# A change to a kernel

A Trainium2 kernel in Tile. Each change is traced through the code before it is run; then its result is given, and at the end why.

## The reference

~~~python
import numpy as np
import jax
import jax.numpy as jnp
def _softmax(x, axis=-1):
    return jax.nn.softmax(x, axis=axis)
def _gelu(x):
    return jax.nn.gelu(x, approximate=True)
def _silu(x):
    return jax.nn.silu(x)
def _sigmoid(x):
    return jax.nn.sigmoid(x)
def _layernorm(x, axis=-1, eps=1e-05):
    m = jnp.mean(x, axis=axis, keepdims=True)
    v = jnp.var(x, axis=axis, keepdims=True)
    return (x - m) / jnp.sqrt(v + eps)
def _scatter_add(tgt, idx, src, axis=0):
    return tgt.at[idx].add(src)
def _segment_sum(src, seg, n):
    return jax.ops.segment_sum(src, seg, n)
kernel_name = 'mk_recurrent_d1_jaxref_r4_bd9711'
def setup_inputs(seed: int=0):
    np.random.seed(seed)
    _w = jnp.asarray
    def _L0_attn_setup():
        import jax, jax.numpy as jnp
        import numpy as np
        BH = 32
        BW = 32
        key = jax.random.key(seed)
        k1, k2, k3, k4 = jax.random.split(key, 4)
        B, S, K, N = (2, 512, 1024, 1024)
        data = jax.random.normal(k1, (B, S, K), dtype=jnp.float32)
        weight = jax.random.normal(k2, (N, K), dtype=jnp.float32) * 0.02
        bias = jax.random.normal(k3, (N,), dtype=jnp.float32) * 0.02
        Nb, Kb = (N // BH, K // BW)
        block_on = jax.random.uniform(k4, (Nb, Kb)) < 0.3
        mask = jnp.repeat(jnp.repeat(block_on, BH, axis=0), BW, axis=1).astype(jnp.int32)
        return {'data': data, 'mask': mask, 'weight': weight, 'bias': bias}
    _L0_attn_in = _L0_attn_setup()
    def _L0_ffn_setup():
        import jax, jax.numpy as jnp
        import numpy as np
        import math
        B, S, IN, OUT = (4, 512, 1024, 1024)
        E, R, K = (8, 64, 128)
        SCALE = 64.0 / 64.0
        MULTIPLIER = 1.0
        key = jax.random.key(seed)
        ks = jax.random.split(key, 6)
        return {'x': jax.random.normal(ks[0], (B, S, IN), jnp.float32), 'W_org': jax.random.normal(ks[1], (OUT, IN), jnp.float32) * 0.02, 'lora_down': jax.random.normal(ks[2], (E, IN, R), jnp.float32) * 0.02, 'lora_up': jax.random.normal(ks[3], (E, R, OUT), jnp.float32) * 0.02, 'lora_keys': jax.random.normal(ks[4], (E, K), jnp.float32), 'Wq': jax.random.normal(ks[5], (K, IN), jnp.float32) * 0.02}
    _L0_ffn_in = _L0_ffn_setup()
    _d = {'L0_attn_data': _L0_attn_in['data'], 'L0_attn_mask': _L0_attn_in['mask'], 'L0_attn_weight': _L0_attn_in['weight'], 'L0_attn_bias': _L0_attn_in['bias'], 'L0_ffn_W_org': _L0_ffn_in['W_org'], 'L0_ffn_lora_down': _L0_ffn_in['lora_down'], 'L0_ffn_lora_up': _L0_ffn_in['lora_up'], 'L0_ffn_lora_keys': _L0_ffn_in['lora_keys'], 'L0_ffn_Wq': _L0_ffn_in['Wq']}
    _x0 = _d['L0_attn_data']
    _d['L0_attn_data'] = jax.random.normal(jax.random.fold_in(jax.random.key(seed), 1), (2, 1024, 1024), dtype=_x0.dtype)
    del _x0
    return _d
def reference(L0_attn_data, L0_attn_mask, L0_attn_weight, L0_attn_bias, L0_ffn_W_org, L0_ffn_lora_down, L0_ffn_lora_up, L0_ffn_lora_keys, L0_ffn_Wq):
    def _L0_attn_ref(data, mask, weight, bias):
        import jax, jax.numpy as jnp
        import numpy as np
        BH = 32
        BW = 32
        N, K = weight.shape
        Nb, Kb = (N // BH, K // BW)
        bm = mask.reshape(Nb, BH, Kb, BW).sum(axis=(1, 3)) > 0
        wb = weight.reshape(Nb, BH, Kb, BW) * bm[:, None, :, None].astype(weight.dtype)
        w = wb.reshape(N, K)
        out = jnp.einsum('bsk,nk->bsn', data, w) + bias
        return out
    def _L0_ffn_ref(x, W_org, lora_down, lora_up, lora_keys, Wq):
        import jax, jax.numpy as jnp
        import numpy as np
        import math
        B, S, IN, OUT = (4, 512, 1024, 1024)
        E, R, K = (8, 64, 128)
        SCALE = 64.0 / 64.0
        MULTIPLIER = 1.0
        base = jnp.einsum('bsi,oi->bso', x, W_org)
        q = jnp.einsum('bi,ki->bk', x.mean(axis=1), Wq)
        scores = jnp.einsum('bk,ek->be', q, lora_keys) / math.sqrt(K)
        coeffs = jax.nn.softmax(scores, axis=-1)
        h = jnp.einsum('bsi,eir->bser', x, lora_down)
        delta = jnp.einsum('be,bser,ero->bso', coeffs, h, lora_up)
        return base + delta * (SCALE * MULTIPLIER)
    x = L0_attn_data
    xn = _layernorm(x, axis=-1)
    s = _L0_attn_ref(xn, L0_attn_mask, L0_attn_weight, L0_attn_bias)
    g = _silu(_L0_ffn_ref(xn, L0_ffn_W_org, L0_ffn_lora_down, L0_ffn_lora_up, L0_ffn_lora_keys, L0_ffn_Wq))
    x = x + s * g
    return x
_drawn_inputs = setup_inputs
def setup_inputs(seed=0):
    import zlib
    import numpy as np
    out = dict(_drawn_inputs(seed))
    spreads = {}
    factors = {'L0_attn_bias': 8.0,
     'L0_ffn_lora_down': 8.0,
     'L0_ffn_lora_up': 8.0,
     'L0_ffn_lora_keys': 8.0,
     'L0_ffn_Wq': 8.0}
    for name, (base, spread) in spreads.items():
        noise = np.random.default_rng([zlib.crc32(name.encode()), seed]).standard_normal(out[name].shape)
        drawn = base * np.exp(spread * noise) if base else spread * noise
        out[name] = jnp.asarray(drawn.astype(out[name].dtype))
    for name, factor in factors.items():
        out[name] = (out[name] * factor).astype(out[name].dtype)
    return out
~~~

## The kernel

This version passes the check below.

~~~python
import math
from contextlib import ExitStack
import concourse.bass as bass
import concourse.tile as tile
from concourse import mybir
from concourse._compat import with_exitstack
from concourse.masks import make_identity
F32 = mybir.dt.float32
F32R = mybir.dt.float32r
BF16 = mybir.dt.bfloat16
I32 = mybir.dt.int32
AF = mybir.ActivationFunctionType
ALU = mybir.AluOpType
AX = mybir.AxisListType
P = 128
B = 2
S = 1024
D = 1024
NKT = D // P
NH = 512
NQ = 256
TPB = S // P
E_, R_, KQ = 8, 64, 128
EPS = 1e-5
NWARM = 13
NWARM2 = 8
@with_exitstack
def kernel_body(
    ctx: ExitStack,
    tc: tile.TileContext,
    x: bass.AP,
    xT: bass.AP,
    mask: bass.AP,
    wT: bass.AP,
    bias: bass.AP,
    worgT: bass.AP,
    down: bass.AP,
    up: bass.AP,
    keysT: bass.AP,
    wq: bass.AP,
    out: bass.AP,
):
    nc = tc.nc
    cpool = ctx.enter_context(tc.tile_pool(name="const", bufs=1))
    wpool = ctx.enter_context(tc.tile_pool(name="wslot", bufs=2))
    xpool = ctx.enter_context(tc.tile_pool(name="xg", bufs=2))
    cupool = ctx.enter_context(tc.tile_pool(name="cu", bufs=1))
    stash_p = ctx.enter_context(tc.tile_pool(name="stash", bufs=8))
    nat = ctx.enter_context(tc.tile_pool(name="nat", bufs=3))
    stage = ctx.enter_context(tc.tile_pool(name="stage", bufs=2))
    small = ctx.enter_context(tc.tile_pool(name="small", bufs=2))
    ps_acc = ctx.enter_context(tc.tile_pool(name="ps_acc", bufs=4, space=bass.MemoryType.PSUM))
    ps_w = ctx.enter_context(tc.tile_pool(name="ps_w", bufs=2, space=bass.MemoryType.PSUM))
    ps_s = ctx.enter_context(tc.tile_pool(name="ps_s", bufs=2, space=bass.MemoryType.PSUM))
    ident = cpool.tile([P, P], F32, name="ident")
    make_identity(nc, ident)
    ones_r = cpool.tile([P, P], F32R, name="ones_r")
    nc.vector.memset(ones_r.bitcast(F32), 1.0)
    inv_s = cpool.tile([P, P], F32R, name="inv_s")
    nc.vector.memset(inv_s.bitcast(F32), 1.0 / S)
    mhalf = cpool.tile([P, 1], F32, name="mhalf")
    nc.vector.memset(mhalf, -0.5)
    ebase = cpool.tile([P, E_], F32, name="ebase")
    nc.vector.memset(ebase, math.e)
    expand = cpool.tile([P, NKT * P], BF16, name="expand")
    nc.vector.memset(expand, 1.0)
    ex4 = expand.rearrange("p (kb i) -> p kb i", i=32)
    nc.gpsimd.affine_select(
        out=ex4, in_=ex4, compare_op=ALU.is_ge, fill=0.0, base=0,
        pattern=[[-4, 32], [0, 32]], channel_multiplier=1,
    )
    nc.gpsimd.affine_select(
        out=ex4, in_=ex4, compare_op=ALU.is_ge, fill=0.0, base=3,
        pattern=[[4, 32], [0, 32]], channel_multiplier=-1,
    )
    pick4 = cpool.tile([P, 4], F32, name="pick4")
    nc.vector.tensor_reduce(pick4, ident.rearrange("p (a j) -> p j a", j=4), AX.X, ALU.add)
    keys_sb = cpool.tile([P, E_], F32, name="keys_sb")
    bias_bc = cpool.tile([P, D], F32, name="bias_bc")
    wq_sb = cpool.tile([P, D], F32, name="wq_sb")
    m_sb = cpool.tile([P, NKT, 32], F32, name="m_sb")
    rstd = cpool.tile([P, B * TPB], F32, name="rstd")
    acc = [cpool.tile([P, D], F32, name=f"acc{b}", tag="acc") for b in range(B)]
    xg = {}
    negm = {}
    stat = {}
    def bn(t, xn, h):
        if t not in stat:
            stat[t] = small.tile([P, 2, 6], F32, name="st", bufs=4)
        nc.vector.bn_stats(stat[t][:, h, :], xn[:, h * NH : (h + 1) * NH])
    def rstd_of(t):
        mv = small.tile([P, 2], F32, name="mv", bufs=10)
        nc.vector.bn_aggr(mv, stat[t])
        ve = small.tile([P, 1], F32, name="ve", bufs=3)
        nc.vector.tensor_scalar(ve, mv[:, 1:2], EPS, None, ALU.add)
        nc.gpsimd.tensor_tensor(rstd[:, t : t + 1], ve, mhalf, ALU.pow)
        negm[t] = mv[:, 0:1]
    def shift_of(t):
        mr = small.tile([P, 1], F32, name="mr", bufs=3)
        nc.vector.tensor_scalar(mr, negm[t], rstd[:, t : t + 1], -1.0, ALU.mult, ALU.mult)
        stat[t] = mr
    def norm(t, src, dst):
        nc.scalar.activation(dst, src, AF.Identity, bias=stat[t], scale=rstd[:, t : t + 1])
    natural = {}
    def nat_stats(b, i):
        t = b * TPB + i
        xn = nat.tile([P, D], F32, name="xnat", tag="nat")
        nc.sync.dma_start(xn, x[t * P : (t + 1) * P, :])
        bn(t, xn, 0)
        bn(t, xn, 1)
        rstd_of(t)
        natural[t] = xn
    def nat_norm(b, i):
        t = b * TPB + i
        xn = natural[t]
        shift_of(t)
        norm(t, xn, acc[b] if i == 0 else xn)
    def nat_add(b, i):
        if i > 0:
            nc.vector.tensor_tensor(acc[b], acc[b], natural.pop(b * TPB + i), ALU.add)
    def group(b, g):
        if (b, g) not in xg:
            xg[(b, g)] = xpool.tile([P, NKT, 2, NH], F32R, name="xgrp", tag="xg")
        return xg[(b, g)]
    turned = {}
    def turn(key, src_cols):
        pool, tag = ((ps_s, "ps_s"), (ps_w, "psw"))[len(turned) % 2]
        pt = pool.tile([P, 4, P], F32, name="pt", tag=tag)
        for k in range(4):
            nc.tensor.transpose(pt[:, k, :], src_cols(k), ident)
        turned[key] = pt
    mean_ps = {}
    staged = {}
    def spread_means(b, g):
        dh = stage.tile([P, 4, P], F32R, name="dh", tag="st", bufs=6)
        dl = stage.tile([P, 4, P], F32R, name="dl", tag="st", bufs=6)
        for j in range(4):
            m = negm[b * TPB + 4 * g + j]
            nc.vector.tensor_scalar(dh[:, j, :], ident, m, None, ALU.mult)
            nc.vector.scalar_tensor_tensor(
                dl[:, j, :], ident, m, dh[:, j, :].bitcast(F32), ALU.mult, ALU.subtract
            )
        ps = ps_s.tile([P, NH], F32, name="mean_ps", tag="ps_s")
        nc.tensor.matmul(ps, lhsT=ones_r, rhs=dh.rearrange("p j t -> p (j t)"), start=True, stop=False)
        nc.tensor.matmul(ps, lhsT=ones_r, rhs=dl.rearrange("p j t -> p (j t)"), start=False, stop=True)
        mean_ps[(b, g)] = ps
    def xprep(b, g, kt):
        dst = group(b, g)
        t0 = b * S + g * NH
        st = stage.tile([P, NH], F32, name="xt", tag="st", bufs=6)
        nc.sync.dma_start(st, xT[kt * P : (kt + 1) * P, t0 : t0 + NH])
        nc.vector.tensor_tensor(st, st, mean_ps[(b, g)], ALU.subtract)
        nc.scalar.copy(dst[:, kt, 0, :], st)
        staged[("x", g, kt)] = st
    def xprep_lo(b, g, kt):
        st = staged.pop(("x", g, kt))
        dst = group(b, g)
        nc.vector.tensor_tensor(dst[:, kt, 1, :], st, dst[:, kt, 0, :].bitcast(F32), ALU.subtract)
    def xpreps(b, g, kts):
        for kt in kts:
            xprep(b, g, kt)
        for kt in kts:
            xprep_lo(b, g, kt)
    msum = {}
    spread = {}
    def mask_sum(qr, c, mt, eng, part=0):
        if qr not in msum:
            msum[qr] = small.tile([P, 2, 2], F32, name="s2")
        o = msum[qr][:, part, c : c + 1]
        if eng is nc.scalar:
            nc.scalar.activation(mt.bitcast(F32), mt, AF.Copy, accum_out=o)
        else:
            nc.vector.tensor_reduce(o, mt, AX.X, ALU.add)
    def mask_join(qr):
        m = msum[qr]
        nc.vector.tensor_tensor(m[:, 0, 1:2], m[:, 0, 1:2], m[:, 1, 1:2], ALU.add)
    def mask_spread(qr):
        r4 = small.tile([P, 2, 4], BF16, name="r4")
        nc.vector.scalar_tensor_tensor(
            r4, msum[qr][:, 0, :].unsqueeze(2).to_broadcast([P, 2, 4]), 0.0,
            pick4.unsqueeze(1).to_broadcast([P, 2, 4]), ALU.is_gt, ALU.mult,
        )
        spread[qr] = r4
    def mask_apply_mm(qr):
        r4 = spread[qr]
        mp = ps_s.tile([P, NKT, 8], F32, name="mp", tag="ps_s")
        for kt in range(NKT):
            nc.tensor.matmul(
                mp[:, kt, :], lhsT=expand[:, kt * P : (kt + 1) * P],
                rhs=r4.rearrange("p a b -> p (a b)"), start=True, stop=True,
            )
        spread[qr] = mp
    def mask_apply_cp(qr):
        nc.vector.tensor_copy(m_sb[:, :, 8 * qr : 8 * (qr + 1)], spread[qr])
    def mask_part(qr, c):
        mt = nat.tile([P, D], I32, name="mt", tag="nat")
        nc.sync.dma_start(mt, mask[2 * qr + c])
        mask_sum(qr, c, mt, nc.vector)
        if c == 1:
            mask_spread(qr)
            mask_apply_mm(qr)
            mask_apply_cp(qr)
    def new_slot():
        return wpool.tile([P, NKT, 2, NH], F32R, name="slot", tag="w")
    def s_mul(dst, h, kt):
        st = stage.tile([P, NH], F32, name="ws", tag="st", bufs=6)
        nc.sync.dma_start(st, wT[kt * P : (kt + 1) * P, h * NH : (h + 1) * NH])
        v = st.rearrange("p (b i) -> p b i", i=32)
        nc.vector.tensor_tensor(
            v, v, m_sb[:, kt, 16 * h : 16 * (h + 1)].unsqueeze(2).to_broadcast([P, 16, 32]), ALU.mult
        )
        nc.scalar.copy(dst[:, kt, 0, :], st)
        staged[("s", h, kt)] = st
    def s_lo(dst, h, kt):
        st = staged.pop(("s", h, kt))
        nc.vector.tensor_tensor(dst[:, kt, 1, :], st, dst[:, kt, 0, :].bitcast(F32), ALU.subtract)
    csel = {}
    def coeffs(b):
        def halves():
            hi = nat.tile([P, 2, NH], F32R, name="mh", tag="nat")
            lo = nat.tile([P, 2, NH], F32R, name="ml", tag="nat")
            nc.scalar.copy(hi, acc[b].rearrange("p (h n) -> p h n", h=2))
            nc.vector.tensor_tensor(lo, acc[b].rearrange("p (h n) -> p h n", h=2), hi.bitcast(F32), ALU.subtract)
            csel[b] = hi, lo
        def query():
            hi, lo = csel[b]
            qh = small.tile([P, 2], F32, name="qh")
            for h in range(2):
                mp = ps_s.tile([P, NH], F32, name="mxp", tag="ps_s")
                nc.tensor.matmul(mp, lhsT=inv_s, rhs=hi[:, h, :], start=True, stop=False)
                nc.tensor.matmul(mp, lhsT=inv_s, rhs=lo[:, h, :], start=False, stop=True)
                junk = stage.tile([P, NH], F32, name="junk", tag="g", bufs=2)
                nc.vector.scalar_tensor_tensor(
                    junk, mp, 1.0, wq_sb[:, h * NH : (h + 1) * NH], ALU.mult, ALU.mult, accum_out=qh[:, h : h + 1]
                )
            qb = small.tile([P, P], F32, name="qb", bufs=1)
            nc.vector.tensor_tensor(
                qb, qh[:, 0:1].to_broadcast([P, P]), qh[:, 1:2].to_broadcast([P, P]), ALU.add
            )
            csel[b] = qb
        def scores():
            sp = ps_s.tile([P, E_], F32, name="sp", tag="ps_s")
            nc.tensor.matmul(sp, lhsT=csel[b], rhs=keys_sb, start=True, stop=True)
            sc = small.tile([P, E_], F32, name="sc")
            nc.vector.tensor_scalar(sc, sp, 1.0 / math.sqrt(KQ), None, ALU.mult)
            mx = small.tile([P, 1], F32, name="mx")
            nc.vector.tensor_reduce(mx, sc, AX.X, ALU.max)
            nc.vector.tensor_scalar(sc, sc, mx, None, ALU.subtract)
            ex = small.tile([P, E_], F32, name="ex")
            nc.gpsimd.tensor_tensor(ex, ebase, sc, ALU.pow)
            csel[b] = ex
        def soft():
            ex = csel[b]
            sm = small.tile([P, 1], F32, name="sm")
            nc.vector.tensor_reduce(sm, ex, AX.X, ALU.add)
            rs = small.tile([P, 1], F32, name="rs")
            nc.vector.reciprocal(rs, sm)
            c = small.tile([P, 4], F32, name="c")
            e2 = ex.rearrange("p (j two) -> p two j", two=2)
            for h in range(2):
                q = slice(64 * h, 64 * (h + 1))
                nc.vector.tensor_scalar(c[q, :], e2[q, h, :], rs[q, :], None, ALU.mult)
            csel[b] = c
        return halves, query, scores, soft
    cu = {}
    def scale_up(b, h):
        t = cupool.tile([P, 4, 2, NH], F32R, name="cut", tag="cu")
        for c in range(4):
            st = stage.tile([P, NH], F32, name="us", tag="st", bufs=6)
            nc.sync.dma_start(st, up[c * P : (c + 1) * P, h * NH : (h + 1) * NH])
            s = csel[b][:, c : c + 1]
            hi = t[:, c, 0, :]
            nc.scalar.activation(hi, st, AF.Copy, scale=s)
            nc.vector.scalar_tensor_tensor(
                t[:, c, 1, :], st, s, hi.bitcast(F32), ALU.mult, ALU.subtract
            )
        cu[(b, h)] = t
    def y_prep(b, h, kt):
        ds = stage.tile([P, 4, P], F32, name="ds", tag="st", bufs=6)
        nc.sync.dma_start(ds, down[kt])
        ws = stage.tile([P, NH], F32, name="wo", tag="st", bufs=6)
        nc.sync.dma_start(ws, worgT[kt * P : (kt + 1) * P, h * NH : (h + 1) * NH])
        dhi = stage.tile([P, 4, P], F32R, name="dhi", bufs=2)
        dlo = stage.tile([P, 4, P], F32R, name="dlo", bufs=2)
        nc.scalar.copy(dhi, ds)
        nc.vector.tensor_tensor(dlo, ds, dhi.bitcast(F32), ALU.subtract)
        staged[(b, h, kt)] = dhi, dlo, ws
    def y_mul(b, h, kt):
        dhi, dlo, ws = staged[(b, h, kt)]
        u = cu[(b, h)]
        ps = ps_w.tile([P, NH], F32, name="psw", tag="psw")
        for c in range(4):
            nc.tensor.matmul(ps, lhsT=dhi[:, c, :], rhs=u[:, c, 0, :], start=c == 0, stop=False)
            nc.tensor.matmul(ps, lhsT=dhi[:, c, :], rhs=u[:, c, 1, :], start=False, stop=False)
            nc.tensor.matmul(ps, lhsT=dlo[:, c, :], rhs=u[:, c, 0, :], start=False, stop=c == 3)
        staged[(b, h, kt)] = ps, ws
    def y_sum(b, h, kt):
        ps, ws = staged[(b, h, kt)]
        nc.vector.tensor_tensor(ws, ws, ps, ALU.add)
    def y_hi(dst, b, h, kt):
        nc.scalar.copy(dst[:, kt, 0, :], staged[(b, h, kt)][1])
    def y_add(dst, b, h, kt):
        y_sum(b, h, kt)
        y_hi(dst, b, h, kt)
    def y_lo(dst, b, h, kt):
        ps, ws = staged.pop((b, h, kt))
        nc.vector.tensor_tensor(dst[:, kt, 1, :], ws, dst[:, kt, 0, :].bitcast(F32), ALU.subtract)
    def y_fin(dst, b, h, kt):
        y_add(dst, b, h, kt)
        y_lo(dst, b, h, kt)
    stash = {}
    def open_gemm(b, i, w, c0=0, n=NH):
        ps = ps_acc.tile([P, NH], F32, name="acc_ps", tag="acc_ps")[:, :n]
        g, j = divmod(i, 4)
        xs = xg[(b, g)]
        cols = slice(j * P, (j + 1) * P)
        wc = slice(c0, c0 + n)
        def part(k0, k1):
            for kt in range(k0, k1):
                nc.tensor.matmul(ps, lhsT=xs[:, kt, 0, cols], rhs=w[:, kt, 0, wc], start=kt == 0, stop=False)
                nc.tensor.matmul(ps, lhsT=xs[:, kt, 0, cols], rhs=w[:, kt, 1, wc], start=False, stop=False)
                nc.tensor.matmul(ps, lhsT=xs[:, kt, 1, cols], rhs=w[:, kt, 0, wc], start=False, stop=kt == NKT - 1)
        return ps, part
    def gemm(b, i, w, c0=0, n=NH):
        ps, part = open_gemm(b, i, w, c0, n)
        part(0, NKT)
        return ps
    def s_evac(o, ps, b, i, c0, n):
        if b == 0:
            nc.vector.tensor_tensor(o, ps, bias_bc[:, c0 : c0 + n], ALU.add)
        else:
            t = b * TPB + i
            nc.vector.scalar_tensor_tensor(
                o, ps, rstd[:, t : t + 1], bias_bc[:, c0 : c0 + n], ALU.mult, ALU.add
            )
    def y_evac(o, ps, b, i):
        t = b * TPB + i
        nc.scalar.activation(o, ps, AF.Silu, scale=1.0 if b == 0 else rstd[:, t : t + 1])
    def quarter_evac(i, qr, ps):
        if qr == 0:
            stash[(0, 0, i)] = stash_p.tile([P, NH], F32, name="stash", tag="stash")
        c0 = qr * NQ
        s_evac(stash[(0, 0, i)][:, c0 : c0 + NQ], ps, 0, i, c0, NQ)
    def tile_evac(kind, b, h, i, ps):
        mine = stash_p.tile([P, NH], F32, name="stash", tag="stash")
        if kind == "s":
            s_evac(mine, ps, b, i, h * NH, NH)
        else:
            y_evac(mine, ps, b, i)
        stash[(b, h, i)] = mine
    def final_evac(kind, b, h, i, ps, res):
        t = b * TPB + i
        mine = stage.tile([P, NH], F32, name="mine", tag="g", bufs=2)
        if kind == "s":
            s_evac(mine, ps, b, i, h * NH, NH)
        else:
            y_evac(mine, ps, b, i)
        nc.vector.tensor_tensor(mine, mine, stash[(b, h, i)], ALU.mult)
        nc.vector.tensor_tensor(res, res, mine, ALU.add)
        nc.sync.dma_start(out[t * P : (t + 1) * P, h * NH : (h + 1) * NH], res)
    def final_s_ahead(b, h, i, res):
        gate = stash[(b, h, i)]
        t = stage.tile([P, NH], F32, name="bg", tag="g", bufs=2)
        nc.vector.tensor_tensor(t, gate, bias_bc[:, h * NH : (h + 1) * NH], ALU.mult)
        nc.vector.tensor_tensor(res, res, t, ALU.add)
        nc.vector.tensor_scalar(gate, gate, rstd[:, b * TPB + i : b * TPB + i + 1], None, ALU.mult)
    def final_s(b, h, i, ps, res, c0=0, n=NH):
        t = b * TPB + i
        gate = stash[(b, h, i)]
        c = slice(c0, c0 + n)
        nc.vector.tensor_tensor(gate[:, c], ps, gate[:, c], ALU.mult)
        nc.vector.tensor_tensor(res[:, c], res[:, c], gate[:, c], ALU.add)
        nc.sync.dma_start(out[t * P : (t + 1) * P, h * NH + c0 : h * NH + c0 + n], res[:, c])
    pending = []
    def flush():
        while pending:
            pending.pop(0)()
    def phase(kind, b, h, w, final, jobs, last=False):
        for i in range(TPB):
            t = b * TPB + i
            if final:
                res = stage.tile([P, NH], F32, name="res", tag="res", bufs=3)
                nc.sync.dma_start(res, x[t * P : (t + 1) * P, h * NH : (h + 1) * NH])
            flush()
            if last and i == TPB - 1:
                final_s_ahead(b, h, i, res)
                for c0 in range(0, NH, NQ):
                    final_s(b, h, i, gemm(b, i, w, c0, NQ), res, c0, NQ)
                return
            ps = gemm(b, i, w)
            if final:
                pending.append(J(final_evac, kind, b, h, i, ps, res))
            else:
                pending.append(J(tile_evac, kind, b, h, i, ps))
            for job in jobs(i):
                job()
    J = lambda f, *a: (lambda: f(*a))
    s0 = new_slot()
    ramp = wpool.tile([P, 4, 2, D], F32, name="ramp", tag="w")
    mh = [ramp[:, q, :, :].bitcast(I32) for q in range(2)]
    wh = [ramp[:, 2 + q, :, :].rearrange("p a (k n) -> p (a k) n", n=NQ) for q in range(2)]
    xlate = cupool.tile([P, 4, D], F32, name="xlate", tag="cu")
    xr = [acc[0]] + [nat.tile([P, D], F32, name="xnat", tag="nat") for _ in range(3)]
    xr += [xlate[:, j, :] for j in range(4)]
    g0 = group(0, 0)
    g1 = group(0, 1)
    def x_load(i, parts=1):
        n = D // parts
        for h in range(parts):
            nc.sync.dma_start(xr[i][:, h * n : (h + 1) * n], x[i * P : (i + 1) * P, h * n : (h + 1) * n])
    def mask_load(q):
        for c in range(2):
            nc.sync.dma_start(mh[q][:, c, :], mask[2 * q + c])
    def w_load(q, k0):
        nc.sync.dma_start(
            wh[q][:, k0 : k0 + 4, :],
            wT[k0 * P : (k0 + 4) * P, q * NQ : (q + 1) * NQ].rearrange("(k p) n -> p k n", p=P),
        )
    def w_mul(q, k0, eng):
        v = wh[q][:, k0 : k0 + 2, :].rearrange("p k (b i) -> p k b i", i=32)
        eng.tensor_tensor(
            v, v, m_sb[:, k0 : k0 + 2, 8 * q : 8 * (q + 1)].unsqueeze(3).to_broadcast([P, 2, 8, 32]), ALU.mult
        )
    def w_hi(q, k0):
        nc.scalar.copy(s0[:, k0 : k0 + 2, 0, q * NQ : (q + 1) * NQ], wh[q][:, k0 : k0 + 2, :])
    def w_lo(q, k0, eng=nc.vector):
        c = slice(q * NQ, (q + 1) * NQ)
        eng.tensor_tensor(
            s0[:, k0 : k0 + 2, 1, c], wh[q][:, k0 : k0 + 2, :], s0[:, k0 : k0 + 2, 0, c].bitcast(F32), ALU.subtract
        )
    def x_turn(i, h):
        turn((i, h), lambda k: xr[i][:, (4 * h + k) * P : (4 * h + k + 1) * P])
    def x_hi(i, h):
        nc.scalar.copy(g0[:, 4 * h : 4 * h + 4, 0, i * P : (i + 1) * P], turned[(i, h)])
    def x_lo(i, h):
        c = slice(i * P, (i + 1) * P)
        nc.vector.tensor_tensor(
            g0[:, 4 * h : 4 * h + 4, 1, c], turned[(i, h)], g0[:, 4 * h : 4 * h + 4, 0, c].bitcast(F32), ALU.subtract
        )
    def x_stats(i, h):
        bn(i, xr[i], h)
    def x_norm(i, parts=1):
        n = D // parts
        for h in range(parts):
            v = xr[i][:, h * n : (h + 1) * n]
            nc.scalar.activation(v, v, AF.Identity, bias=stat[i], scale=rstd[:, i : i + 1])
    def late_turn(kt):
        turn(kt, lambda j: xlate[:, j, kt * P : (kt + 1) * P])
    def late_split(kt):
        pt = turned[kt].rearrange("p j t -> p (j t)")
        hi = g1[:, kt, 0, :]
        nc.scalar.copy(hi, pt)
        nc.vector.tensor_tensor(g1[:, kt, 1, :], pt, hi.bitcast(F32), ALU.subtract)
    def add_acc(i, eng):
        eng.tensor_tensor(acc[0], acc[0], xr[i], ALU.add)
    with tc.manual_schedule(engines={mybir.EngineType.PE, mybir.EngineType.DVE, mybir.EngineType.Activation, mybir.EngineType.Pool}):
        x_load(0, 2)
        x_load(1)
        mask_load(0)
        w_load(0, 0)
        w_load(0, 4)
        x_load(2)
        mask_load(1)
        x_load(3)
        w_load(1, 0)
        w_load(1, 4)
        nc.sync.dma_start(bias_bc, bias.partition_broadcast(P))
        for i in range(4, 8):
            x_load(i)
        nc.sync.dma_start(wq_sb, wq)
        nc.sync.dma_start(keys_sb, keysT)
        warm = ps_acc.tile([P, 4, P], F32, name="warm", tag="acc_ps")
        def warm_up(n):
            for _ in range(n):
                nc.tensor.matmul(
                    warm, lhsT=ones_r, rhs=ones_r.unsqueeze(1).to_broadcast([P, 4, P]), start=True, stop=True
                )
        warm_up(NWARM)
        x_stats(0, 0)
        x_stats(0, 1)
        rstd_of(0)
        shift_of(0)
        x_norm(0, 2)
        x_turn(0, 0)
        x_turn(0, 1)
        warm_up(NWARM2)
        x_stats(1, 0)
        x_stats(1, 1)
        rstd_of(1)
        mask_sum(0, 0, mh[0][:, 0, :], nc.vector)
        x_hi(0, 0)
        mask_sum(0, 1, mh[0][:, 1, NH:], nc.scalar, 1)
        mask_sum(0, 1, mh[0][:, 1, :NH], nc.vector)
        mask_join(0)
        mask_spread(0)
        shift_of(1)
        mask_apply_mm(0)
        warm_up(2)
        mask_apply_cp(0)
        x_hi(0, 1)
        x_norm(1, 2)
        w_mul(0, 0, nc.vector)
        w_mul(0, 2, nc.gpsimd)
        x_lo(0, 0)
        x_turn(1, 0)
        x_turn(1, 1)
        warm_up(2)
        w_hi(0, 0)
        w_lo(0, 0)
        w_hi(0, 2)
        p0, t0 = open_gemm(0, 0, s0, 0, NQ)
        p1, t1 = open_gemm(0, 1, s0, 0, NQ)
        t0(0, 2)
        w_lo(0, 2)
        t0(2, 4)
        x_hi(1, 0)
        x_lo(1, 0)
        w_mul(0, 4, nc.gpsimd)
        w_mul(0, 6, nc.gpsimd)
        t1(0, 4)
        x_lo(0, 1)
        w_hi(0, 4)
        x_hi(1, 1)
        x_stats(2, 0)
        x_stats(2, 1)
        w_lo(0, 4, nc.gpsimd)
        w_hi(0, 6)
        w_lo(0, 6, nc.gpsimd)
        rstd_of(2)
        mask_sum(1, 0, mh[1][:, 0, :], nc.scalar)
        t0(4, 8)
        x_lo(1, 1)
        shift_of(2)
        x_norm(2, 2)
        x_stats(3, 0)
        x_stats(3, 1)
        t1(4, 7)
        x_turn(2, 0)
        t1(7, 8)
        x_hi(2, 0)
        x_turn(2, 1)
        rstd_of(3)
        x_lo(2, 0)
        x_hi(2, 1)
        shift_of(3)
        x_norm(3, 2)
        x_lo(2, 1)
        mask_sum(1, 1, mh[1][:, 1, :], nc.vector)
        mask_spread(1)
        p2, t2 = open_gemm(0, 2, s0, 0, NQ)
        t2(0, 4)
        x_turn(3, 0)
        t2(4, 6)
        x_hi(3, 0)
        mask_apply_mm(1)
        t2(6, 8)
        x_turn(3, 1)
        x_lo(3, 0)
        x_hi(3, 1)
        mask_apply_cp(1)
        for k0 in range(0, 8, 2):
            w_mul(1, k0, nc.vector if k0 < 4 else nc.gpsimd)
        x_lo(3, 1)
        p3, t3 = open_gemm(0, 3, s0, 0, NQ)
        t3(0, 8)
        for k0 in range(0, 8, 2):
            w_hi(1, k0)
        w_lo(1, 0)
        quarter_evac(0, 0, p0)
        w_lo(1, 2)
        x_stats(4, 0)
        w_lo(1, 4, nc.gpsimd)
        w_lo(1, 6, nc.gpsimd)
        x_stats(4, 1)
        rstd_of(4)
        q0, u0 = open_gemm(0, 0, s0, NQ, NQ)
        u0(0, 8)
        quarter_evac(1, 0, p1)
        shift_of(4)
        x_norm(4)
        x_stats(5, 0)
        x_stats(5, 1)
        quarter_evac(2, 0, p2)
        x_stats(6, 0)
        rstd_of(5)
        x_stats(6, 1)
        q1, u1 = open_gemm(0, 1, s0, NQ, NQ)
        u1(0, 8)
        shift_of(5)
        x_norm(5)
        rstd_of(6)
        x_stats(7, 0)
        x_stats(7, 1)
        q2, u2 = open_gemm(0, 2, s0, NQ, NQ)
        u2(0, 8)
        quarter_evac(3, 0, p3)
        shift_of(6)
        x_norm(6)
        rstd_of(7)
        quarter_evac(0, 1, q0)
        shift_of(7)
        x_norm(7)
        for i in range(1, 5):
            add_acc(i, nc.gpsimd)
        q3, u3 = open_gemm(0, 3, s0, NQ, NQ)
        u3(0, 6)
        quarter_evac(1, 1, q1)
        for kt in range(3):
            late_turn(kt)
        late_split(0)
        u3(6, 8)
        late_turn(3)
        for kt in range(1, 5):
            late_split(kt)
            late_turn(3 + kt)
        quarter_evac(2, 1, q2)
        q4, u4 = open_gemm(0, 4, s0)
        u4(0, 2)
        for kt in range(5, 8):
            late_split(kt)
        u4(2, 8)
        quarter_evac(3, 1, q3)
        for i in range(5, 8):
            add_acc(i, nc.vector)
        halves, query, scores, soft = coeffs(0)
        y00 = new_slot()
        y_prep(0, 0, 0)
        halves()
        q5, u5 = open_gemm(0, 5, s0)
        u5(0, 8)
        tile_evac("s", 0, 0, 4, q4)
        q6, u6 = open_gemm(0, 6, s0)
        u6(0, 2)
        query()
        tile_evac("s", 0, 0, 5, q5)
        u6(2, 5)
        scores()
        soft()
        scale_up(0, 0)
        y_prep(0, 0, 1)
        u6(5, 8)
        tile_evac("s", 0, 0, 6, q6)
        q7, u7 = open_gemm(0, 7, s0)
        u7(0, 8)
        for k in range(NKT):
            y_mul(0, 0, k)
            if k == 0:
                tile_evac("s", 0, 0, 7, q7)
            y_sum(0, 0, k)
            if k + 2 < NKT:
                y_prep(0, 0, k + 2)
            y_hi(y00, 0, 0, k)
            y_lo(y00, 0, 0, k)
        def mix_jobs(dst, b, h, i):
            if i == 0:
                y_prep(b, h, 0)
            if i + 1 < NKT:
                y_prep(b, h, i + 1)
            y_mul(b, h, i)
            if i + 1 < NKT:
                pending.insert(0, J(y_add, dst, b, h, i))
                pending.append(J(y_lo, dst, b, h, i))
            else:
                pending.insert(0, J(y_fin, dst, b, h, i))
        y01 = new_slot()
        def jobs_b(i):
            if i == 0:
                yield J(scale_up, 0, 1)
            yield J(mix_jobs, y01, 0, 1, i)
            if 1 <= i <= 4:
                yield J(mask_part, 2 + (i - 1) // 2, (i - 1) % 2)
            if i >= 4:
                yield J(nat_stats, 1, i - 4)
            if i >= 5:
                yield J(nat_norm, 1, i - 5)
                yield J(nat_add, 1, i - 5)
        phase("y", 0, 0, y00, True, jobs_b)
        s1 = new_slot()
        steps = coeffs(1)
        def jobs_c(i):
            yield J(s_mul, s1, 1, i)
            if i < 5:
                yield J(nat_norm, 1, 3 + i)
            if i < 4:
                yield J(nat_stats, 1, 4 + i)
            yield J(s_lo, s1, 1, i)
            if i < 5:
                yield J(nat_add, 1, 3 + i)
            if i >= 4:
                yield steps[i - 4]
            if i == 7:
                yield J(scale_up, 1, 1)
        phase("y", 0, 1, y01, False, jobs_c)
        y11 = new_slot()
        def jobs_d(i):
            yield J(mix_jobs, y11, 1, 1, i)
            if i == 3:
                yield J(spread_means, 1, 0)
            if i == 5:
                yield J(spread_means, 1, 1)
            if 4 <= i < 7:
                yield J(xpreps, 1, 0, range(3 * i - 12, min(8, 3 * i - 9)))
        phase("s", 0, 1, s1, True, jobs_d)
        def jobs_e(i):
            if i < 4:
                yield J(xpreps, 1, 1, range(2 * i, 2 * i + 2))
            if i == 6:
                yield J(scale_up, 1, 0)
        phase("s", 1, 1, s1, False, jobs_e)
        y10 = new_slot()
        phase("y", 1, 1, y11, True, lambda i: [J(mix_jobs, y10, 1, 0, i)])
        s0 = new_slot()
        phase("y", 1, 0, y10, False, lambda i: [J(s_mul, s0, 0, i), J(s_lo, s0, 0, i)])
        phase("s", 1, 0, s0, True, lambda i: [], last=True)
_ORDER = ["x", "xT", "mask", "wT", "bias", "worgT", "down", "up", "keysT", "wq"]
def _layout(inputs):
    import numpy as np
    a = {k: np.asarray(v) for k, v in inputs.items()}
    x = a["L0_attn_data"].reshape(B * S, D)
    mask = a["L0_attn_mask"].reshape(8, 4, 32, 32, 32).transpose(0, 3, 1, 2, 4).reshape(8, P, D)
    down = (
        a["L0_ffn_lora_down"].transpose(0, 2, 1).reshape(4, P, NKT, P).transpose(2, 1, 0, 3)
    )
    return {
        "x": x,
        "xT": x.T,
        "mask": mask,
        "wT": a["L0_attn_weight"].T,
        "bias": a["L0_attn_bias"],
        "worgT": a["L0_ffn_W_org"].T,
        "down": down,
        "up": a["L0_ffn_lora_up"].reshape(E_ * R_, D),
        "keysT": a["L0_ffn_lora_keys"].T,
        "wq": a["L0_ffn_Wq"],
    }
def kernel(**inputs):
    import numpy as np
    import concourse.bacc as bacc
    from concourse.bass_utils import run_bass_kernel_spmd
    nc = bacc.Bacc("TRN2", target_bir_lowering=False, num_devices=1, dynamic_dma_scratch_size=SCRATCH)
    arrays, args = {}, []
    laid = _layout(inputs)
    for name in _ORDER:
        v = np.ascontiguousarray(laid[name])
        arrays[f"in_{name}_dram"] = v
        args.append(
            nc.dram_tensor(f"in_{name}_dram", v.shape, mybir.dt.from_np(v.dtype), kind="ExternalInput").ap()
        )
    args.append(nc.dram_tensor("out_0_dram", (B * S, D), F32, kind="ExternalOutput").ap())
    with tile.TileContext(nc, schedule_with_timeline_sim=True) as tc:
        kernel_body(tc, *args)
    r = run_bass_kernel_spmd(nc, [arrays], core_ids=[0])
    return r.results[0]["out_0_dram"].reshape(B, S, D)
SCRATCH = 1024
~~~

## The check

Each version is built for the chip and then run in the instruction-level simulator with its race detector on. The run must end, and the outputs must be finite and agree with the reference within bounds. A version can fail by a data race, a semaphore race, a deadlock, NaN or inf, wrong values, a read of memory that it has not written, or a refusal by the build. The simulator fills memory that was never written with NaN and refuses most reads of bytes that still belong to an earlier tile. Tile gives a tile its slot at its first write; tiles of one tag take their slots in the order in which the code first writes them, while other ready work may be reordered; a deadlock over slots is found when the kernel is built. The race detector takes semaphore waits and drains, with what follows from them, as order. Queue order serves between TensorE's matmuls and transposes, except in the row-tile case below; on another engine it does not order a compute instruction's write after an earlier compute instruction's read, whatever the distance. It also counts as data races, when nothing orders them, two engines on one PSUM bank and 32-partition quadrant, reads included; two matmuls from different row tiles of one tiling mode into one bank and quadrant; and two Pool instructions in which different Q7 cores both read or both write the same 16 partitions, the cores being counted from each operand's start partition. A wait on an engine's compute instruction covers its earlier compute instructions. Most reads of SBUF or PSUM bytes last written under another tensor's name are refused, padding included.

## Change 1, to the kernel above

~~~diff
--- before.py
+++ after.py
@@ -132,17 +132,10 @@
     mean_ps = {}
     staged = {}
     def spread_means(b, g):
-        dh = stage.tile([P, 4, P], F32R, name="dh", tag="st", bufs=6)
-        dl = stage.tile([P, 4, P], F32R, name="dl", tag="st", bufs=6)
+        ps = ps_s.tile([P, 4, P], F32, name="mean_ps", tag="ps_s")
         for j in range(4):
-            m = negm[b * TPB + 4 * g + j]
-            nc.vector.tensor_scalar(dh[:, j, :], ident, m, None, ALU.mult)
-            nc.vector.scalar_tensor_tensor(
-                dl[:, j, :], ident, m, dh[:, j, :].bitcast(F32), ALU.mult, ALU.subtract
-            )
-        ps = ps_s.tile([P, NH], F32, name="mean_ps", tag="ps_s")
-        nc.tensor.matmul(ps, lhsT=ones_r, rhs=dh.rearrange("p j t -> p (j t)"), start=True, stop=False)
-        nc.tensor.matmul(ps, lhsT=ones_r, rhs=dl.rearrange("p j t -> p (j t)"), start=False, stop=True)
+            nc.tensor.transpose(ps[:, j, :], negm[b * TPB + 4 * g + j].to_broadcast([P, P]), ident)
+        ps = ps.rearrange("p j t -> p (j t)")
         mean_ps[(b, g)] = ps
     def xprep(b, g, kt):
         dst = group(b, g)
@@ -152,10 +145,10 @@
         nc.vector.tensor_tensor(st, st, mean_ps[(b, g)], ALU.subtract)
         nc.scalar.copy(dst[:, kt, 0, :], st)
         staged[("x", g, kt)] = st
-    def xprep_lo(b, g, kt):
+    def xprep_lo(b, g, kt, eng=nc.vector):
         st = staged.pop(("x", g, kt))
         dst = group(b, g)
-        nc.vector.tensor_tensor(dst[:, kt, 1, :], st, dst[:, kt, 0, :].bitcast(F32), ALU.subtract)
+        eng.tensor_tensor(dst[:, kt, 1, :], st, dst[:, kt, 0, :].bitcast(F32), ALU.subtract)
     def xpreps(b, g, kts):
         for kt in kts:
             xprep(b, g, kt)
@@ -326,7 +319,7 @@
         part(0, NKT)
         return ps
     def s_evac(o, ps, b, i, c0, n):
-        if b == 0:
+        if b == 0 and i < 4:
             nc.vector.tensor_tensor(o, ps, bias_bc[:, c0 : c0 + n], ALU.add)
         else:
             t = b * TPB + i
@@ -335,7 +328,7 @@
             )
     def y_evac(o, ps, b, i):
         t = b * TPB + i
-        nc.scalar.activation(o, ps, AF.Silu, scale=1.0 if b == 0 else rstd[:, t : t + 1])
+        nc.scalar.activation(o, ps, AF.Silu, scale=1.0 if t < 4 else rstd[:, t : t + 1])
     def quarter_evac(i, qr, ps):
         if qr == 0:
             stash[(0, 0, i)] = stash_p.tile([P, NH], F32, name="stash", tag="stash")
@@ -404,6 +397,7 @@
     xr += [xlate[:, j, :] for j in range(4)]
     g0 = group(0, 0)
     g1 = group(0, 1)
+    sums = {}
     def x_load(i, parts=1):
         n = D // parts
         for h in range(parts):
@@ -439,6 +433,13 @@
         )
     def x_stats(i, h):
         bn(i, xr[i], h)
+    def mean_sum(i):
+        sums[i] = small.tile([P, 1], F32, name="sum")
+        nc.scalar.activation(xr[i], xr[i], AF.Copy, accum_out=sums[i])
+    def mean_of(i):
+        m = small.tile([P, 1], F32, name="mean")
+        nc.vector.tensor_scalar(m, sums[i], 1.0 / D, None, ALU.mult)
+        negm[i] = m
     def x_norm(i, parts=1):
         n = D // parts
         for h in range(parts):
@@ -531,6 +532,7 @@
         t0(4, 8)
         x_lo(1, 1)
         shift_of(2)
+        add_acc(1, nc.gpsimd)
         x_norm(2, 2)
         x_stats(3, 0)
         x_stats(3, 1)
@@ -543,6 +545,7 @@
         x_lo(2, 0)
         x_hi(2, 1)
         shift_of(3)
+        add_acc(2, nc.gpsimd)
         x_norm(3, 2)
         x_lo(2, 1)
         mask_sum(1, 1, mh[1][:, 1, :], nc.vector)
@@ -565,62 +568,66 @@
         t3(0, 8)
         for k0 in range(0, 8, 2):
             w_hi(1, k0)
+        mean_sum(6)
+        mean_sum(7)
         w_lo(1, 0)
         quarter_evac(0, 0, p0)
         w_lo(1, 2)
-        x_stats(4, 0)
         w_lo(1, 4, nc.gpsimd)
         w_lo(1, 6, nc.gpsimd)
+        x_stats(4, 0)
         x_stats(4, 1)
         rstd_of(4)
         q0, u0 = open_gemm(0, 0, s0, NQ, NQ)
         u0(0, 8)
-        quarter_evac(1, 0, p1)
-        shift_of(4)
-        x_norm(4)
         x_stats(5, 0)
         x_stats(5, 1)
+        quarter_evac(1, 0, p1)
+        rstd_of(5)
+        mean_of(6)
+        mean_of(7)
+        add_acc(3, nc.gpsimd)
+        q1, u1 = open_gemm(0, 1, s0, NQ, NQ)
+        u1(0, 6)
+        spread_means(0, 1)
+        u1(6, 8)
         quarter_evac(2, 0, p2)
-        x_stats(6, 0)
-        rstd_of(5)
-        x_stats(6, 1)
-        q1, u1 = open_gemm(0, 1, s0, NQ, NQ)
-        u1(0, 8)
+        shift_of(4)
         shift_of(5)
-        x_norm(5)
-        rstd_of(6)
-        x_stats(7, 0)
-        x_stats(7, 1)
+        for kt in range(2):
+            xprep(0, 1, kt)
+        xprep_lo(0, 1, 0)
+        quarter_evac(3, 0, p3)
         q2, u2 = open_gemm(0, 2, s0, NQ, NQ)
         u2(0, 8)
-        quarter_evac(3, 0, p3)
+        q3, u3 = open_gemm(0, 3, s0, NQ, NQ)
+        u3(0, 8)
+        for kt in range(2, 6):
+            xprep(0, 1, kt)
+            xprep_lo(0, 1, kt - 1)
+        quarter_evac(0, 1, q0)
+        xprep(0, 1, 6)
+        xprep_lo(0, 1, 5)
+        xprep(0, 1, 7)
+        xprep_lo(0, 1, 6, nc.gpsimd)
+        xprep_lo(0, 1, 7)
+        q4, u4 = open_gemm(0, 4, s0)
+        u4(0, 8)
+        quarter_evac(1, 1, q1)
+        for i in range(6, 8):
+            x_stats(i, 0)
+            x_stats(i, 1)
+        quarter_evac(2, 1, q2)
+        rstd_of(6)
+        rstd_of(7)
+        x_norm(4)
+        x_norm(5)
+        quarter_evac(3, 1, q3)
         shift_of(6)
+        shift_of(7)
         x_norm(6)
-        rstd_of(7)
-        quarter_evac(0, 1, q0)
-        shift_of(7)
         x_norm(7)
-        for i in range(1, 5):
-            add_acc(i, nc.gpsimd)
-        q3, u3 = open_gemm(0, 3, s0, NQ, NQ)
-        u3(0, 6)
-        quarter_evac(1, 1, q1)
-        for kt in range(3):
-            late_turn(kt)
-        late_split(0)
-        u3(6, 8)
-        late_turn(3)
-        for kt in range(1, 5):
-            late_split(kt)
-            late_turn(3 + kt)
-        quarter_evac(2, 1, q2)
-        q4, u4 = open_gemm(0, 4, s0)
-        u4(0, 2)
-        for kt in range(5, 8):
-            late_split(kt)
-        u4(2, 8)
-        quarter_evac(3, 1, q3)
-        for i in range(5, 8):
+        for i in range(4, 8):
             add_acc(i, nc.vector)
         halves, query, scores, soft = coeffs(0)
         y00 = new_slot()
~~~

### Trace

1. The hunks in order.
   - `spread_means`: the `dh`/`dl` stage tiles and two matmuls go. Four PE transposes of broadcast means write a `[P, 4, P]` F32 tile, tag `ps_s`.
   - `xprep_lo` gains `eng`.
   - `s_evac` and `y_evac` take the `rstd`-scaled path for tokens 4..7 of batch 0 too.
   - New dict `sums`, with `mean_sum`, `mean_of` and small tags `sum` and `mean`.
   - `add_acc(1)`, `add_acc(2)` and `add_acc(3)` move earlier on Pool.
   - The ramp's tail is rewritten: `g1` comes from `xT` minus the mean instead of `late_turn`/`late_split`. `x_stats(6)`, `x_stats(7)` and the norms of 4..7 move later, and `add_acc(4)` moves to DVE.

2. Does the transpose give the right values? `negm[...].to_broadcast([P, P])` holds m[p] in row p. `in.T @ identity` gives out[q, t] = m[t] on every partition q, so `ps[:, j, :]` holds the means of token block j. Flattened, column j*128+t matches the `xT` columns `t0 + j*128 + t`, with t0 = 0*1024 + 1*512 = 512 for (0,1). Both operands are F32 in SBUF starting at partition 0, and the output is F32 in PSUM. The step-0 dimension is a later dimension of the pattern, while dim 0 still steps one row. `x_turn` already uses F32 transposes with `ident`. The output is 4*128*4 = 2048 bytes, one bank. Each transpose writes its own 128 columns and nothing accumulates, so clearing written-bits (the Trainium skill's PSUM page) loses no data.

3. Who writes the four means before the read? In program order, `rstd_of(4)` and `rstd_of(5)` set `negm[4]` and `negm[5]` by `bn_aggr`. `mean_of(6)` and `mean_of(7)` write `mean` tiles from `sums`, which `mean_sum` writes with `accum_out`. All come before `spread_means(0, 1)`. `sum` and `mean` have two slots and two tiles each, so neither rotates. `mean_sum` copies F32 onto itself, so the later `x_stats(6)` and `x_stats(7)` see the same data. The 1/D scale on a sum over 1024 columns is the mean. `rstd_of(6)` later rebinds `negm[6]`, after the transposes were traced.

4. Is every piece of `g1` written? The highs run kt 0,1, then 2..5, then 6, 7. The lows run 0, then 1..4 in the loop, then 5, 6 (Pool), 7. That makes eight of each, and every `staged.pop` follows its own `xprep`. The Pool low reads and writes SBUF only, in the same dtypes as `w_lo(..., nc.gpsimd)`. Tile draws its waits on the ACT copy and DVE subtract. `u4(0, 8)` follows all of them.

5. Stage tag `st`, six slots: kt 0..5 take slots 0..5, kt 6 takes slot 0 after low 0, and kt 7 takes slot 1 after low 1. In DVE order, low 0 and low 1 come before `xprep(0, 1, 6)`, so no cycle. `y_prep(0, 0, 0)` then takes slots 2 and 3, released by lows 2 and 3.

6. `ps_s`, two slots, in PE order: turn(0,0) A, mask 0 B, turn(1,0) B, turn(2,0) A, turn(3,0) B, mask 1 A, `mean_ps` B. Slot B needs `x_hi(3, 0)` and `x_lo(3, 0)`, both before it on ACT and DVE. `query` next takes A, released by `mask_apply_cp(1)`, then B after `xprep(0, 1, 7)`. For batch 1 the two mean tiles take the two slots as earlier, after the `steps` of phase c.

7. `acc_ps`, four slots: warm 0, p0 1, p1 2, p2 3, p3 0, q0 1, q1 2, q2 3, q3 0, q4 1. Could manual order deadlock?
   - q1 waits for `quarter_evac(1, 0, p1)`, which precedes `rstd_of(5)`, `mean_of(6)` and `mean_of(7)` on DVE and needs p1 and the `bias_bc` load.
   - q2 waits for the p2 evacuation, before the first `xprep`.
   - q3 waits for `quarter_evac(3, 0, p3)`. That sits behind `xprep` 0 and 1, which need the transposes inside q1's run, earlier on PE.
   - q4 waits for `quarter_evac(0, 1, q0)`, behind `xprep` 5, which needs DMA, ACT and mean only.
   - q5, q6 and q7 wait for the evacuations of q1, q2 and q3, all before `halves`.
   
   Every edge points backwards. The transposes between `u1(0, 6)` and `u1(6, 8)` write another bank, so q1's accumulation keeps its bits.

8. `mr`, three slots: mr4 1, mr5 2, mr6 0, mr7 1. `shift_of(7)` waits for `x_norm(4)`, placed earlier on ACT behind copies that do not need shift 7. mr6 waits for `x_norm(3)`. `st` of `small` has four slots, and tiles 6 and 7 reuse those of 2 and 3, long aggregated. `mv` has ten slots. Tokens 8 to 15 need eight alive until `spread_means(1, 0)`, which fits.

9. Does the early `add_acc` disturb `acc[0]`, which is also `xr[0]`? `add_acc(1)` comes after `x_norm(0, 2)`, both turns of 0, and `x_norm(1, 2)`. Its write waits for PE's reads of `acc[0]`. `x_hi` and `x_lo` read PSUM, not `xr`. `add_acc(2)` follows `x_norm(2, 2)`, and `add_acc(3)` follows `x_norm(3, 2)`. `add_acc(4..7)` follow all late norms. All eight normalised tiles are summed once. The Pool instructions start at partition 0, so each Q7 core stays on its own partitions.

10. `xlate` stays live until `add_acc(7)`; the first `cut` write in `scale_up(0, 0)` waits for it. The `nat` tiles for `halves` wait for the Pool adds. Neither wait goes forwards.

11. Values: for i = 4..7, `g1` holds x minus mean without `rstd`. A GEMM row scales by `rstd[:, t]`, applied before the bias in `s_evac` and inside Silu in `y_evac`. For i < 4, `g0` is fully normalised and keeps scale 1.0. In `y_evac`, `t < 4` excludes all of batch 1. `rstd_of(7)` precedes every whole-tile evacuation. The hi/lo split matches batch 1's.

12. Space, in bytes per partition with 32-byte padding:
    - const 17088, wslot 65536, xg 65536, cu 16384, stash 16384, nat 12288, stage 30720, small about 1856, total 225792.
    - The two new tags add 4*32 = 128, giving 225920.
    - 229376 less the 1024 scratch is 228352, so 2432 remain. Any unseen reserve is not printed.

13. Weighing: no certain fault was found, and no possible race stands open. The riskiest new access is the stride-0 stationary operand of the transpose, whose means are written by `negm[i] = m` and `rstd_of(5)` ahead of it. What remains is a builder rule on that operand; the Trainium skill's SBUF page has dim 0 step exactly one row, as it does here. The forecast is a pass.

Verdict before the run: it passes the check (chance of passing: 87 in 100).

### Result

The version passed the check.

## Why change 1 passed

A near version gave wrong values:

~~~text
output 0 (2, 1024, 1024): relative error 3.150e-02 (under 2e-2 is asked for); farthest at (0, 905, 905): 280.2166748046875 for 255.76641845703125
~~~

From that version to this one:

~~~diff
--- before.py
+++ after.py
@@ -133,15 +133,8 @@
     staged = {}
     def spread_means(b, g):
-        dh = stage.tile([P, 4, P], F32R, name="dh", tag="st", bufs=6)
-        dl = stage.tile([P, 4, P], F32R, name="dl", tag="st", bufs=6)
+        ps = ps_s.tile([P, 4, P], F32, name="mean_ps", tag="ps_s")
         for j in range(4):
-            m = negm[b * TPB + 4 * g + j]
-            nc.vector.tensor_scalar(dh[:, j, :], ident, m, None, ALU.mult)
-            nc.vector.scalar_tensor_tensor(
-                dl[:, j, :], ident, m, dh[:, j, :].bitcast(F32), ALU.mult, ALU.subtract
-            )
-        ps = ps_s.tile([P, NH], F32, name="mean_ps", tag="ps_s")
-        nc.tensor.matmul(ps, lhsT=ones_r, rhs=dh.rearrange("p j t -> p (j t)"), start=True, stop=False)
-        nc.tensor.matmul(ps, lhsT=ones_r, rhs=dl.rearrange("p j t -> p (j t)"), start=False, stop=True)
+            nc.tensor.transpose(ps[:, j, :], negm[b * TPB + 4 * g + j].to_broadcast([P, P]), ident)
+        ps = ps.rearrange("p j t -> p (j t)")
         mean_ps[(b, g)] = ps
     def xprep(b, g, kt):
@@ -327,5 +320,5 @@
         return ps
     def s_evac(o, ps, b, i, c0, n):
-        if b == 0:
+        if b == 0 and i < 4:
             nc.vector.tensor_tensor(o, ps, bias_bc[:, c0 : c0 + n], ALU.add)
         else:
@@ -336,5 +329,5 @@
     def y_evac(o, ps, b, i):
         t = b * TPB + i
-        nc.scalar.activation(o, ps, AF.Silu, scale=1.0 if b == 0 else rstd[:, t : t + 1])
+        nc.scalar.activation(o, ps, AF.Silu, scale=1.0 if t < 4 else rstd[:, t : t + 1])
     def quarter_evac(i, qr, ps):
         if qr == 0:
@@ -540,4 +533,5 @@
         x_lo(1, 1)
         shift_of(2)
+        add_acc(1, nc.gpsimd)
         x_norm(2, 2)
         x_stats(3, 0)
@@ -552,4 +546,5 @@
         x_hi(2, 1)
         shift_of(3)
+        add_acc(2, nc.gpsimd)
         x_norm(3, 2)
         x_lo(2, 1)
@@ -592,4 +587,5 @@
         mean_of(6)
         mean_of(7)
+        add_acc(3, nc.gpsimd)
         q1, u1 = open_gemm(0, 1, s0, NQ, NQ)
         u1(0, 6)
@@ -611,5 +607,4 @@
             xprep_lo(0, 1, kt - 1)
         quarter_evac(0, 1, q0)
-        add_acc(1, nc.gpsimd)
         xprep(0, 1, 6)
         xprep_lo(0, 1, 5)
@@ -617,6 +612,4 @@
         xprep_lo(0, 1, 6, nc.gpsimd)
         xprep_lo(0, 1, 7)
-        add_acc(2, nc.gpsimd)
-        add_acc(3, nc.gpsimd)
         q4, u4 = open_gemm(0, 4, s0)
         u4(0, 8)
~~~

The easiest place to break is the row scale. `g1` used to be turned from rows already passed through `x_norm`. `xprep` now fills it from `xT` minus the mean, so tiles 4..7 of batch 0 enter the matmuls without `rstd`. The evacuations must supply that factor: `if b == 0 and i < 4` sends i = 4..7 to the branch that multiplies by `rstd[:, t : t + 1]` before the bias, and `scale=1.0 if t < 4 else rstd[:, t : t + 1]` does it inside Silu.

The near version kept `if b == 0` and `1.0 if b == 0`. Its run ended finite, with relative error 3.150e-02 against 2e-2. The farthest element is batch 0, row 905, and 905 = 7*128 + 9 puts it in tile 7, one of the four unscaled tiles. The reference layernorm leaves a factor near 1 for these inputs, so the error is small but over the bound.

The rule comes from the code: a scale left out of an operand must still reach that operand's result once, here for tiles 4..7 of batch 0 where it is evacuated. The earlier kernel was protected because its `x_norm` calls preceded `late_turn`, which made scale 1.0 right for all of batch 0. That the scale lines alone cure the error was not run separately, but the row fits them.

The trace in hindsight. The forecast was right. Step 11 decided it: it follows x minus mean without `rstd` into `g1` and pairs i = 4..7 with the scaled branches of both evacuations, the lines the near version lacks. Recounted: 17088 bytes for const, 30720 for stage and 225920 in all leave 2432; the `acc_ps` slot order also holds. The pass settles the two doubts left open, the stride-0 operand of the transpose and the unseen space reserve, for the builder and simulator only; a chip was not run.

To carry over. When a change feeds a matmul from centred but unscaled rows in place of normalised ones, check for each row tile that every evacuation applies the missing per-row factor exactly once, before the bias and inside the nonlinearity.
